# A change to a kernel

A Trainium2 kernel in raw Bass. Each change is traced through the code before it is run; then its result is given, and at the end why.

## The inputs

From the reference program:

~~~python
kernel_name = 'mk_prb_d1_jaxref_r2_9d93a5'
~~~

The reference program's inputs, by name, type and shape:

~~~text
L0_attn_x: float32 [2, 4096, 512]
L0_attn_A_ssm: float32 [512, 16]
L0_attn_B_ssm: float32 [512, 16]
L0_attn_C_ssm: float32 [512, 16]
L0_attn_D_ssm: float32 [512]
L0_attn_scale1: float32 [512]
L0_attn_scale2: float32 [512]
L0_attn_w1: float32 [512, 2048]
L0_attn_b1: float32 [2048]
L0_attn_w2: float32 [2048, 512]
L0_attn_b2: float32 [512]
L0_ffn_w_gate: float32 [1408, 512]
L0_ffn_w_up: float32 [1408, 512]
L0_ffn_w_down: float32 [512, 1408]
~~~

## The kernel

This version passes the check below. Parts that the changes do not touch are left out, as marked.

~~~python
from contextlib import ExitStack
import concourse.bass as bass
from concourse import mybir
ALU = mybir.AluOpType
ACT = mybir.ActivationFunctionType
F32 = mybir.dt.float32
F32R = mybir.dt.float32r
I32 = mybir.dt.int32
AX = mybir.AxisListType.X
P = 128
TOK = 8192
NT = TOK // P
D = 512
KD = D // P
FI = 1408
FF = 2048
NST = 16
# ... lines 18 to 32 stand in the diff
        + [("w", 27), ("w", 28), ("h", 1), ("w", 29), ("x", 1)] + [("w", i) for i in range(30, 34)])
NJ = len(HEAD)
JOBS = list(HEAD)
for _s in range(3, NSTEP + 1):
    JOBS.append(("h", _s - 1))
    if _s % 3 == 0 and _s // 3 < NT - 1:
        JOBS.append(("x", _s // 3 + 1))
JOF = {job: m for m, job in enumerate(JOBS)}
LASTJ = len(JOBS) - 1
# ... lines 42 to 50 left out
def turns(s):
    h = h_jobs(s - 1)[0]
    x = h_jobs(s - 2)[1]
    return [m for m in (h, x) if m is not None]
TURNS = list(range(NJ)) + [m for s in range(NSTEP + 2) for m in turns(s)]
TPOS = {m: n + 1 for n, m in enumerate(TURNS)}
# ... lines 57 to 63 left out
LOADS = [p for p in PLAN if p]
LOADAT = {p: n for n, p in enumerate(LOADS)}
LATER = PLAN[8:]
def plan_slice(s):
    def upto(s):
        return min(len(LATER), (len(LATER) * (s + 1) + S0 - 4) // (S0 - 3))
    return range(upto(s - 1) if s else 0, max(upto(s), upto(s - 1) if s else 0))
def job_width(m):
    kind, i = JOBS[m]
    if kind == "x" or (kind == "w" and i < 22):
        return 512
    return CW[(i - 22) // 4] if kind == "w" else CW[i % 3]
def build(nc, x, A, B, C, Dv, sc1, sc2, w1, b1, w2, b2, wg, wu, wd, cst, out):
# ... lines 77 to 83 stand in the diff
    r_V = nc.dram_tensor("r_V", [P, D * NST], F32, kind="Internal").ap()
    r_s = nc.dram_tensor("r_s", [3, D * NST], F32, kind="Internal").ap()
    with ExitStack() as ctx:
        def sbt(c, name, shape, dt=F32):
            return c.enter_context(nc.sbuf_tensor(name, shape, dt))
        def sem(name):
            return ctx.enter_context(nc.semaphore(name))
# ... lines 91 to 104 stand in the diff
        Wu = [sbt(actx, f"Wu{h}", [P, KD, FI], F32R) for h in range(2)]
        xin = sbt(actx, "xin", [P, 4, 512])
        src = sbt(actx, "src", [P, 2, 512])
        qa = sbt(actx, "qa", [P, 3, 512])
        qb = sbt(actx, "qb", [P, 2, 512])
        qs = sbt(actx, "qs", [P, 4, 2, 32])
        XT = [sbt(actx, f"XT{h}", [P, 2, KD, P], F32R) for h in range(2)]
        HT = [sbt(actx, f"HT{h}", [P, 2, 4, P], F32R) for h in range(2)]
        sg = sbt(actx, "sg", [P, 512])
        st6 = sbt(actx, "st6", [P, 2, 6])
# ... lines 115 to 120 stand in the diff
        kE = sbt(kctx, "kE", [P, 4, P + 1])
        kC = sbt(kctx, "kC", [P, 4, P])
        kW = sbt(kctx, "kW", [P, NST, P])
        kR = sbt(kctx, "kR", [P, 256])
        kvb = sbt(kctx, "kvb", [P, 4, 256])
        kve = sbt(kctx, "kve", [P, 4, 256])
        kctx.close()
        ub = sbt(pctx, "ub", [P, 32, 8, 16])
# ... lines 129 to 142 stand in the diff
        Wp = {}
        def piece(f):
            Wp[f] = [sbt(mctx, f"Wp{f}_{h}", [P, 2, D], F32R) for h in range(2)]
        for f in range(9, 14):
            piece(f)
        xl1 = sbt(mctx, "xl1", [P, D])
        yl1 = sbt(mctx, "yl1", [P, D])
# ... lines 150 to 168 left out
        zx, xl, yl = [zx0, zx1], [xl0, xl1], [yl0, yl1]
        PB, ACC = [bank[7], bank[4]], bank[0:4]
        mctx.close()
        s_mx, s_sc, s_rc, s_rw, s_pa, s_ab = sem("mx"), sem("sc"), sem("rc"), sem("rw"), sem("pa"), sem("ab")
        s_t, s_q, s_ph, s_tr, s_hi, s_lo, s_src = (
            sem("t"), sem("q"), sem("ph"), sem("tr"), sem("hi"), sem("lo"), sem("src"))
        s_g, s_gu, s_sg, s_dn, s_z = sem("g"), sem("gu"), sem("sg"), sem("dn"), sem("z")
# ... lines 176 to 192 stand in the diff
            return 0 if t < 4 else t % 2
        def before(t):
            return t - 1 if 1 <= t <= 4 else t - 2 if t >= 6 else None
        def w_dst(i):
            if i < 22:
                W = (Wg, Wu)[i % 2]
# ... lines 199 to 206 left out
        def job_dst(m):
            kind, i = JOBS[m]
# ... lines 209 to 226 left out
        def sync_program(e):
            def load_w(m):
                if m >= NJ or HEAD[m][0] == "h":
                    return
                kind, i = HEAD[m]
# ... lines 232 to 235 left out
            def px_load(n):
                if n >= len(LOADS):
                    return
                if n >= 4:
                    kind, t = LOADS[n - 4]
# ... lines 241 to 251 left out
            def kernel_w_out(j):
                if j % 8 == 7:
# ... lines 254 to 256 left out
                    e.dma_start(r_W[g * P:(g + 1) * P, o * P:(o + 8) * P],
                                kW[:, o:o + 8].rearrange("p n k -> p (n k)")).then_inc(d_rW[i % 2], 16)
            def kernel_row(g):
                e.wait_ge(s_kR, g + 1)
                e.dma_start(r_K[g * P:(g + 1) * P], kR[:]).then_inc(d_rK, 16)
            def u_out(t):
                if t % 8 == 7:
                    b = t // 8
# ... lines 265 to 290 stand in the diff
                else:
                    e.wait_ge(s_pa, (36, 37, 34, 35)[i] + 1)
                e.dma_start(xin[:, i % 4], xt[i]).then_inc(d_xs[i % 4], 16)
            def z_out(i):
# ... lines 295 to 306 stand in the diff
                e.wait_ge(s_hi, LASTJ + 1)
                e.wait_ge(s_lo, LASTJ + 1)
                e.wait_ge(s_ph, LASTJ + 1)
                for i in range(4):
                    e.wait_ge(d_zo[i], 16 * (NT // 4))
            def vectors():
                ssm_done()
                e.dma_start(b2r[:], bass.AP(b2.tensor, 0, [[0, P], [1, D]])).then_inc(d_cv[0], 16)
                e.dma_start(vec[:, 16:20], sc2.rearrange("(k p) -> p k", p=P), allow_slow_non_contiguous=True
# ... lines 316 to 335 left out
            def pre_load(t):
# ... lines 337 to 339 left out
                if t == 5:
                    e.wait_ge(s_dn, NSTEP)
                    e.wait_ge(s_gu, NSTEP)
                if p is not None:
                    e.wait_ge(s_hs, p + 1)
# ... lines 345 to 352 stand in the diff
                    e.wait_ge(s_zx0, t)
                e.dma_start(zl[:], r_Z[t]).then_inc(d_zl, 16)
            def prepare(t, part):
                if t >= NT:
                    return
                if part == 0 and t + 1 < NT:
                    z_load(t + 1)
                if part == 2:
                    if t < 4:
                        pre_load(t + 1)
                    elif t < NT - 2:
                        pre_load(t + 2)
            def window(s):
                i, k = s // 3, s - S0
                if s >= 5 and s % 3 == 2 and s <= NSTEP:
                    z_out(i - 1)
                for n in plan_slice(s):
                    if LATER[n]:
# ... lines 371 to 399 stand in the diff
                px_load(n)
            for m in range(NJ + 2):
# ... lines 402 to 410 left out
                if 4 <= m < 36:
                    h = m - 4
                    e.wait_ge(s_kVm, h + 1)
                    e.dma_start(r_V[:, h * 256:(h + 1) * 256], kve[:, h % 4]).then_inc(d_rV[h % 4], 16)
                if 0 <= j < 64:
                    kernel_w_out(j + 1)
                if m == 1:
# ... lines 418 to 426 stand in the diff
                if m == NJ - 1:
# ... lines 428 to 430 left out
            for s in range(NSTEP + 1):
                window(s)
                if s == PRE0 - 1:
# ... lines 434 to 456 left out
            for i in range(8):
# ... lines 458 to 473 stand in the diff
            def gu_half(s, bi, part=range(KD)):
                i, c = s // 3, s % 3
                n, o = CW[c], CO[c]
                W, bk = ((Wg, GB[s % 2]), (Wu, UB_[s % 2]))[bi]
                for k in part:
                    for p_, (xh, wh) in enumerate(PASSES):
                        if bi == 0 and k == 0 and p_ == 0:
                            e.wait_ge(s_lo, max(TPOS[JOF["x", i]], TPOS[WLAST]))
                            if s >= 2:
                                e.wait_ge(s_src, NSOURCE[JOF["h", s - 2]])
                        ins = e.matmul(bk[:, 0:n], XT[xh][:, i % 2, k, :], W[wh][:, k, o:o + n],
                                       start=(k == 0 and p_ == 0), stop=(k == KD - 1 and p_ == 2))
                        if k == KD - 1 and p_ == 2:
                            ins.then_inc((s_g, s_gu)[bi], 1)
            def down(s):
                i, c = s // 3, s % 3
                nk = CW[c] // P
                m = JOF["h", s]
                for k in range(nk):
                    for p_, (hh, wh) in enumerate(PASSES):
# ... lines 494 to 499 left out
                        ins = e.matmul(DNB[:], HT[hh][:, s % 2, k, :], Wd[wh][:, 4 * c + k, :],
                                       start=(c == 0 and k == 0 and p_ == 0),
                                       stop=(c == 2 and k == nk - 1 and p_ == 2))
                        if k == nk - 1 and p_ == 2:
                            ins.then_inc(s_dn, 1)
            def kernel_sum(j):
                g, n = j // NST, j % NST
                e.wait_ge(s_kC, j + 1)
                if g >= 2 and n == 0:
# ... lines 509 to 556 stand in the diff
                    e.wait_ge(s_z, NT)
                    e.wait_ge(s_lo, LASTJ + 1)
                else:
                    e.wait_ge(s_hlo, t - 1)
                for k in range(KD):
                    ins = e.matmul(T[:, k * P:(k + 1) * P], X[:, k * P:(k + 1) * P], ident,
                                   is_transpose=True, start=True, stop=True)
                ins.then_inc(s_hs, 1)
            def mlp1(n):
# ... lines 566 to 570 left out
                    e.wait_ge(s_gl, n - 1)
# ... lines 572 to 578 stand in the diff
                                       start=(k == 0 and p_ == 0), stop=(k == KD - 1 and p_ == 2))
                ins.then_inc(s_w1, 1)
            def mlp2(n):
# ... lines 582 to 585 left out
                if n == 0:
                    e.wait_ge(s_src, NSOURCE[JOF["h", NSTEP - 1]])
                for j in range(4):
                    if f == 0 and b:
                        e.wait_ge(s_o, 4 * (b - 1) + j + 1)
                    for p_, (gh, wh) in enumerate(PASSES):
                        ins = e.matmul(ACC[j][:], G2[gh][:, n % 2, j * P:(j + 1) * P], Wp[f][wh][:, 1, :],
# ... lines 593 to 625 left out
        def vector_program(e):
            n_rs = [0, 0]
            def rsqrt(which, s_step, v, y, t, s_end=None):
# ... lines 629 to 645 left out
                def best():
                    after()
                    ins = e.scalar_tensor_tensor(y, t, 1.5, y, ALU.add, ALU.mult)
# ... lines 649 to 666 left out
            def front(m, between=None):
                kind, i = JOBS[m]
# ... lines 669 to 684 left out
                if kind == "w":
                    e.wait_ge(s_rc, m + 1)
                    e.tensor_scalar(r_, r_, SHRINK, None, ALU.mult).then_inc(s_rw, 1)
            def mid_a(m):
                n = job_width(m)
                Aa, Bb = qa[:, m % 3, 0:n], qb[:, m % 2, 0:n]
                e.wait_ge(s_ab, m + 1)
                e.scalar_tensor_tensor(Aa, Bb, FLOOR, Aa, ALU.max, ALU.add).then_inc(s_t, 1)
            def mid_b(m):
                n = job_width(m)
                Aa, Bb = qa[:, m % 3, 0:n], qb[:, m % 2, 0:n]
                e.wait_ge(s_t, m + 1)
                e.scalar_tensor_tensor(Bb, Bb, FLOOR, Aa, ALU.max, ALU.subtract).then_inc(s_q, 1)
# ... lines 698 to 704 stand in the diff
                n = LOADAT["bn", t]
                e.wait_ge(d_px[n % 4], 16 * (n // 4 + 1))
# ... lines 707 to 711 left out
            def batch_rsqrt(b):
                v = rtmp[:, 0].rearrange("p (a c) -> p a c", a=2)
# ... lines 714 to 741 left out
            def kernel_heads():
# ... lines 743 to 753 left out
                e.reciprocal(ks[:, OM], ks[:, OM]).then_inc(s_kd, 1)
                e.wait_ge(s_kd, 5)
                e.scalar_tensor_tensor(ks[:, OM], ks[:, TH], 2.0, ks[:, OM], ALU.mult, ALU.mult).then_inc(s_kd, 1)
                e.wait_ge(s_kd, 6)
                e.wait_ge(d_kin[1], 16)
                e.tensor_tensor(ks[:, CF], ks[:, OM], kA[:, 1], ALU.mult).then_inc(s_kd, 1)
                e.wait_ge(s_kd, 7)
                e.wait_ge(d_kin[4], 16)
                e.tensor_tensor(ks[:, CF], ks[:, CF], kv[:, 1].unsqueeze(2).to_broadcast([P, 4, NST]), ALU.mult
                                ).then_inc(s_kd, 1)
                e.wait_ge(s_kd, 8)
                e.wait_ge(d_kin[2], 16)
                e.tensor_tensor(ks[:, CC], ks[:, CF], kA[:, 2], ALU.mult).then_inc(s_kd, 1)
# ... lines 767 to 782 stand in the diff
                e.wait_ge(d_xs[i % 4], 16 * (i // 4 + 1))
                e.tensor_tensor(xin[:, i % 4], DNB[:], xin[:, i % 4], ALU.add).then_inc(s_z, 1)
            todo = []
            def window(s):
                i, c = s // 3, s % 3
# ... lines 788 to 810 stand in the diff
                for n in plan_slice(s):
                    if not LATER[n]:
                        continue
                    kind, t = LATER[n]
                    if kind == "bn":
# ... lines 816 to 818 left out
                    if kind == "bn" and t % 8 == 7:
                        todo.extend(batch_rsqrt(t // 8))
                    if kind == "uw" or t == 15:
# ... lines 822 to 829 stand in the diff
                    hi, lo = Wp[f][0][:, r], Wp[f][1][:, r]
                    e.wait_ge(s_whi, n + 1)
                    e.tensor_tensor(lo, wst[:, n % 2], hi.bitcast(F32), ALU.subtract).then_inc(s_wlo, 1)
            def tile_add(t):
                X, Y = xl[slot(t)][:], yl[slot(t)][:]
                e.wait_ge(d_xl[t % 2], 16 * (t // 2 + 1))
# ... lines 836 to 842 stand in the diff
                ss, vv, yy, tt = (rs2[:, t % 2, i:i + 1] for i in range(4))
                e.wait_ge(s_sq, t + 1)
                e.tensor_scalar(vv, ss, 1.0 / D, 1e-6, ALU.mult, ALU.add).then_inc(s_r2, 1)
# ... lines 846 to 850 left out
                e.tensor_scalar(X, X, yy, None, ALU.mult).then_inc(s_hs0, 1)
            def tile_low(t):
                b, j = t // 4, t % 4
                T = bank[7] if t < 4 else [bank[5], bank[6]][t % 2]
                H = [hT[h][b % 2] for h in range(2)]
                e.wait_ge(s_hhi, t + 1)
                for k in range(KD):
                    ins = e.scalar_tensor_tensor(
# ... lines 859 to 882 left out
            for m in range(NJ + 2):
                if m < NJ:
                    kind, i = HEAD[m]
# ... lines 886 to 928 left out
        def scalar_program(e):
            def magnitude(m):
# ... lines 931 to 934 left out
                e.activation(qb[:, m % 2, 0:n], qa[:, m % 3, 0:n], ACT.Abs, scale=BIG).then_inc(s_ab, 1)
            def high(m):
# ... lines 937 to 943 stand in the diff
                if kind == "h" and i >= 2:
                    e.wait_ge(s_dn, i - 1)
                e.activation(hi, tin, ACT.Copy).then_inc(s_hi, 1)
            def silu(s):
# ... lines 948 to 951 left out
                e.activation(sg[:, 0:n], GB[s % 2][:, 0:n], ACT.Silu).then_inc(s_sg, 1)
            def kernel_heads():
                e.wait_ge(d_kin[0], 16)
                e.activation(ks[:, E0], kA[:, 0], ACT.Exp).then_inc(s_ka, 1)
                e.wait_ge(s_kd, 1)
                e.activation(ks[:, TH], ks[:, LAM], ACT.Tanh, scale=0.5).then_inc(s_ka, 1)
                e.activation(ks[:, A8], ks[:, LAM], ACT.Exp, scale=-128.0).then_inc(s_ka, 1)
            def kernel_taps(j):
# ... lines 960 to 970 stand in the diff
                    e.wait_ge(s_kd, 9)
                if j >= 4:
                    e.wait_ge(s_kK, j - 3)
                e.activation(kC[:, j % 4], kE[:, j % 4, 1:P + 1], ACT.Copy, scale=ks[:, CC, g, n:n + 1]
                             ).then_inc(s_kC, 1)
            def kernel_row(g):
                e.wait_ge(s_kK, g * NST + 16)
# ... lines 978 to 981 left out
                e.activation(kR[:, 0:P - 1], KB[g % 2][:, 0:P - 1], ACT.Copy).then_inc(s_kRa, 1)
                e.wait_ge(s_kRa, g + 1)
                e.activation(kR[:, P - 1:P], KB[g % 2][:, P - 1:P], ACT.Identity, bias=kv[:, 0, g:g + 1]
                             ).then_inc(s_kR, 1)
# ... lines 986 to 1008 stand in the diff
                if s == 2:
# ... lines 1010 to 1028 stand in the diff
                    e.wait_ge(d_wl[n % 2], 16 * (n // 2 + 1))
                    e.activation(Wp[f][0][:, r], wst[:, n % 2], ACT.Copy).then_inc(s_whi, 1)
            def tile_square(t):
# ... lines 1032 to 1034 left out
                e.activation(yl[slot(t)][:], xl[slot(t)][:], ACT.Square, accum_out=rs2[:, t % 2, 0:1]
                             ).then_inc(s_sq, 1)
            def tile_high(t):
                b, j = t // 4, t % 4
                T = bank[7] if t < 4 else [bank[5], bank[6]][t % 2]
                H = hT[0][b % 2]
# ... lines 1041 to 1050 left out
                for k in range(KD):
                    ins = e.activation(H[:, k, j * P:(j + 1) * P], T[:, k * P:(k + 1) * P], ACT.Copy,
                                       scale=vec[:, 16 + k:17 + k])
# ... lines 1054 to 1108 left out
        def gpsimd_program(e):
            def scaled(m):
                kind, i = JOBS[m]
# ... lines 1112 to 1118 left out
                e.tensor_tensor(blk(qa[:, m % 3, 0:n]), blk(job_src(m)), bc(qs[:, m % 4, 1, 0:n // 16], n // 16),
                                ALU.mult).then_inc(s_pa, 1)
            def dequant(m):
                n = job_width(m)
                e.wait_ge(s_q, m + 1)
                e.tensor_tensor(blk(qa[:, m % 3, 0:n]), blk(qb[:, m % 2, 0:n]), bc(qs[:, m % 4, 0, 0:n // 16], n // 16),
                                ALU.mult).then_inc(s_ph, 1)
            def kernel_w(j):
                if j % 2:
                    g, n = j // NST, j % NST
                    e.wait_ge(s_kE, j + 1)
                    if j == 1:
                        e.wait_ge(d_kin[2], 16)
                    if j >= 16:
                        i = j // 8 - 2
                        e.wait_ge(d_rW[i % 2], 16 * (i // 2 + 1))
                    e.tensor_tensor(kW[:, n - 1:n + 1], kE[:, j % 4 - 1:j % 4 + 1, P - 1::-1],
                                    kA[:, 2, g, n - 1:n + 1].unsqueeze(2).to_broadcast([P, 2, P]), ALU.mult
                                    ).then_inc(s_kWn, 1)
            def kernel_v(h):
# ... lines 1139 to 1152 stand in the diff
                h, x_ = h_jobs(s)
# ... lines 1154 to 1170 stand in the diff
                e.wait_ge(d_zl, 16 * (t + 1))
# ... lines 1172 to 1175 left out
                elif t == 4:
                    e.wait_ge(s_lo, LASTJ + 1)
                    e.wait_ge(s_z, NT)
                    for i in range(4):
                        e.wait_ge(d_zo[i], 16 * (NT // 4))
                e.tensor_tensor(zz, zl[:], b2r[:], ALU.add).then_inc(s_zx0, 1)
# ... lines 1182 to 1228 left out
def constants():
    import math
    import numpy as np
    c = np.zeros((P, C_N), np.float32)
    c[:, C_ID:C_ID + P] = np.eye(P, dtype=np.float32)
# ... lines 1234 to 1241 stand in the diff
    import concourse.bacc as _bacc
# ... lines 1243 to 1255 left out
~~~

## The check

Each version is built for the chip and then run in the instruction-level simulator with its race detector on. The run must end, and the outputs must be finite and agree with the reference within bounds. A version can fail by a data race, a semaphore race, a deadlock, NaN or inf, wrong values, a read of memory that it has not written, or a refusal by the build. The simulator fills memory that was never written with NaN and refuses most reads of bytes that still belong to an earlier tile.

## Change 1, to the kernel above

~~~diff
--- before.py
+++ after.py
@@ -18,15 +18,15 @@
 CW = [512, 512, 384]
 CO = [0, 512, 1024]
 NSTEP = 3 * NT
-NU = 64
+NV = 32
 NB = NT // 4
-S0 = 50
-PRE0 = S0 + 2 * NU + 2
+S0 = 112
+PRE0 = 180
 BIG = 4194304.0
 FLOOR = 1.5 * BIG
 SHRINK = 1.0 - 1.5 * 2.0 ** -22
 MAGIC = float(0x5F3759DF)
-C_ID, C_IOTA, C_DT, C_J, C_MASK, C_N = 0, 128, 257, 273, 274, 290
+C_ID, C_DT, C_J, C_MASK, C_IOTA, C_N = 0, 128, 144, 145, 149, 278
 E0, LAM, TH, OM, CF, CC, A8, NL = range(8)
 PASSES = ((0, 0), (0, 1), (1, 0))
 HEAD = ([("w", i) for i in range(22)] + [("x", 0)] + [("w", i) for i in range(22, 27)] + [("h", 0)]
@@ -77,7 +77,7 @@
     xt = x.rearrange("b (c t) d -> (b c) t d", t=P)
     ot = out.rearrange("b (c t) d -> (b c) t d", t=P)
     r_U = nc.dram_tensor("r_U", [32, P, NT, 16], F32, kind="Internal").ap()
-    r_Y = nc.dram_tensor("r_Y", [32, P, NT, 16], F32, kind="Internal").ap()
+    r_Y = nc.dram_tensor("r_Y", [16, P, P * 16], F32, kind="Internal").ap()
     r_Z = nc.dram_tensor("r_Z", [NT, P, D], F32, kind="Internal").ap()
     r_K = nc.dram_tensor("r_K", [D, 256], F32, kind="Internal").ap()
     r_W = nc.dram_tensor("r_W", [D, NST * P], F32, kind="Internal").ap()
@@ -91,14 +91,14 @@
         def sems(name, n):
             return [sem(f"{name}{i}") for i in range(n)]
         bank = [ctx.enter_context(nc.psum_tensor(f"bank{i}", [P, 512], F32)) for i in range(8)]
-        GB, UB_, TRB, DNB, SSB = [bank[0], bank[2]], [bank[1], bank[3]], [bank[4], bank[5]], bank[6], bank[7]
+        GB, UB_, TRB, DNB, SSB = [bank[0], bank[2]], [bank[1], bank[3]], bank[5], bank[6], [bank[4], bank[7]]
         KB = [bank[6], bank[7]]
-        cs = sbt(ctx, "cs", [P, C_N])
+        cs = sbt(ctx, "cs", [P, C_IOTA])
         ident = cs[:, C_ID:C_ID + P]
         mv = sbt(ctx, "mv", [P, NT, 2])
         rst = sbt(ctx, "rst", [P, 8, 2, 8])
-        rtmp = sbt(ctx, "rtmp", [P, 3, 16])
-        a128 = sbt(ctx, "a128", [P, NU])
+        rtmp = sbt(ctx, "rtmp", [P, 2, 16])
+        a128 = sbt(ctx, "a128", [P, 2 * NV])
         actx = ExitStack()
         Wd = [sbt(actx, f"Wd{h}", [P, 11, D], F32R) for h in range(2)]
         Wg = [sbt(actx, f"Wg{h}", [P, KD, FI], F32R) for h in range(2)]
@@ -115,6 +115,7 @@
         pctx = ExitStack()
         px = sbt(pctx, "px", [P, 4, D])
         kctx = ExitStack()
+        kI = sbt(kctx, "kI", [P, P + 1])
         kA = sbt(kctx, "kA", [P, 3, 4, NST])
         kv = sbt(kctx, "kv", [P, 2, 4])
         ks = sbt(kctx, "ks", [P, 8, 4, NST])
@@ -129,14 +130,14 @@
         pctx.close()
         sctx = ExitStack()
         base_ssm = nc.sbuf_base
-        sT = sbt(sctx, "sT", [P, 2, 8, P])
-        sV = sbt(sctx, "sV", [P, 2, P])
-        sW = sbt(sctx, "sW", [P, 2, P])
         sU = sbt(sctx, "sU", [P, NT, 16])
-        sUc = sbt(sctx, "sUc", [P, 16, NT])
-        sY = sbt(sctx, "sY", [P, NT, 16])
-        sS = sbt(sctx, "sS", [P, 16, 32])
-        sB = sbt(sctx, "sB", [P, 16, 32])
+        sUc = sbt(sctx, "sUc", [P, 2, 16, NT])
+        sT = sbt(sctx, "sT", [P, 2, 2, 4, P])
+        sV = sbt(sctx, "sV", [P, 2, 4, 2, NST])
+        sW = sbt(sctx, "sW", [P, 2, 2, P])
+        sY = sbt(sctx, "sY", [P, P, 16])
+        sS = sbt(sctx, "sS", [P, 4, 32])
+        sB = sbt(sctx, "sB", [P, 2, 4, 32])
         sctx.close()
         actx.close()
         mctx = ExitStack()
@@ -176,17 +177,17 @@
         s_bn, s_ba, s_rs, s_rb, s_uw = sem("bn"), sem("ba"), sem("rs"), sem("rb"), sem("uw")
         s_kd, s_ka, s_kE, s_kC, s_kK = sem("kd"), sem("ka"), sem("kE"), sem("kC"), sem("kK")
         s_kRa, s_kR, s_kWn, s_kVe, s_kVm = sem("kRa"), sem("kR"), sem("kWn"), sem("kVe"), sem("kVm")
-        s_uc, s_sT, s_e, s_scan, s_sb, s_y, s_yo, s_sBz = (
-            sem("uc"), sem("sT"), sem("e"), sem("scan"), sem("sb"), sem("y"), sem("yo"), sem("sBz"))
+        s_uc, s_e, s_scan, s_sb, s_y, s_yo, s_sz = (
+            sem("uc"), sem("e"), sem("scan"), sem("sb"), sem("y"), sem("yo"), sem("sz"))
         s_whi, s_wlo, s_xn, s_x1, s_sq, s_r2, s_hs0 = (
             sem("whi"), sem("wlo"), sem("xn"), sem("x1"), sem("sq"), sem("r2"), sem("hs0"))
         s_hs, s_hhi, s_hlo, s_zx0, s_zx1 = sem("hs"), sem("hhi"), sem("hlo"), sem("zx0"), sem("zx1")
         s_w1, s_gl, s_ghi, s_glo, s_w2, s_acc, s_o = (
             sem("w1"), sem("gl"), sem("ghi"), sem("glo"), sem("w2"), sem("acc"), sem("o"))
-        d_cs, d_kin, d_xin, d_px = sem("d_cs"), sems("d_kin", 5), sems("d_xin", 4), sems("d_px", 4)
+        d_cs, d_kin, d_xin, d_px = sem("d_cs"), sems("d_kin", 6), sems("d_xin", 4), sems("d_px", 4)
         d_rs, d_a128, d_rW, d_rK = sems("d_rs", 3), sem("d_a128"), sems("d_rW", 2), sem("d_rK")
         d_vb, d_ve, d_rV, d_uo = sems("d_vb", 4), sems("d_ve", 4), sems("d_rV", 4), sem("d_uo")
-        d_sU, d_sV, d_sW, d_sT, d_sYo = sem("d_sU"), sems("d_sV", 2), sems("d_sW", 2), sem("d_sT"), sem("d_sYo")
+        d_sU, d_sV, d_sW, d_sT, d_sYo = sem("d_sU"), sems("d_sV", 2), sems("d_sW", 2), sems("d_sT", 2), sem("d_sYo")
         d_xs, d_zo, d_cv, d_wl = sems("d_xs", 4), sems("d_zo", 4), sems("d_cv", 3), sems("d_wl", 2)
         d_xl, d_yl, d_zl, d_oo = sems("d_xl", 2), sems("d_yl", 2), sem("d_zl"), sems("d_oo", 8)
         def slot(t):
@@ -265,26 +266,42 @@
                     e.wait_ge(s_uw, t + 1)
                     e.dma_start(r_U[:, :, 8 * b:8 * b + 8, :].rearrange("g t c k -> t g (c k)"),
                                 ub[:].rearrange("p g c k -> p g (c k)")).then_inc(d_uo, 16)
-            def ssm_load(u):
-                g = u // 2
-                if u == 0:
-                    e.wait_ge(d_uo, 16 * 8)
-                if u % 2 == 0:
-                    if g:
-                        e.wait_ge(s_uc, g)
-                    e.dma_start(sU[:], r_U[g]).then_inc(d_sU, 16)
-                if u >= 2:
-                    e.wait_ge(s_y, u - 1)
-                e.dma_start(sV[:, u % 2], r_V[:, u * P:(u + 1) * P]).then_inc(d_sV[u % 2], 16)
-                e.dma_start(sW[:, u % 2], bass.AP(r_W.tensor, 8 * u * NST * P, [[P, P], [1, P]])
-                            ).then_inc(d_sW[u % 2], 16)
-            def ssm_load_t(u):
-                if u:
-                    e.wait_ge(s_sT, u)
+            def u_load(g):
+                if g:
+                    e.wait_ge(s_uc, g)
                 else:
                     e.wait_ge(d_uo, 16 * 8)
-                e.dma_start(sT[:, 0], bass.AP(r_K.tensor, 8 * u * 256, [[1, P], [256, 8], [1, P]])
-                            ).then_inc(d_sT, 16)
+                e.dma_start(sU[:], r_U[g]).then_inc(d_sU, 16)
+            def first_channel(v, h):
+                return 32 * (v // 2) + 8 * (v % 2) + 4 * h
+            def decay_load(n):
+                q, i, h = n // 8, n // 4 % 2, n % 4
+                e.wait_ge(d_rs[2], 16)
+                e.dma_start(a128[32 * q + 16 * i:32 * q + 16 * i + 16, h::4],
+                            bass.AP(r_s.tensor, 2 * D * NST + NST * (4 * h + q + 16 * i), [[1, NST], [32 * NST, 16]]),
+                            allow_slow_non_contiguous=True).then_inc(d_a128, 16)
+            def v_load(v):
+                for h in range(2):
+                    if v:
+                        e.wait_ge(s_e, 2 * v)
+                    else:
+                        e.wait_ge(d_uo, 16 * 8)
+                    for i in range(2):
+                        e.dma_start(sV[:, h, :, i], bass.AP(r_V.tensor, NST * (first_channel(v, h) + 16 * i),
+                                                            [[D * NST, P], [NST, 4], [1, NST]])).then_inc(d_sV[h], 16)
+            def tw_load(v):
+                if v:
+                    e.wait_ge(s_y, v)
+                else:
+                    e.wait_ge(s_sz, 2)
+                for h in range(2):
+                    for i in range(2):
+                        e.dma_start(sT[:, h, i], bass.AP(r_K.tensor, 256 * (first_channel(v, h) + 16 * i),
+                                                         [[1, P], [256, 4], [1, P]])).then_inc(d_sT[h], 16)
+                    for q in range(4):
+                        e.dma_start(sW[32 * q:32 * q + 32, h, q % 2],
+                                    bass.AP(r_W.tensor, NST * P * (first_channel(v, h) + q),
+                                            [[16 * NST * P, 2], [P, NST], [1, P]])).then_inc(d_sW[h], 16)
             def x_load(i):
                 if i >= 4:
                     e.wait_ge(d_zo[i % 4], 16 * (i // 4))
@@ -295,12 +312,12 @@
                 e.wait_ge(s_z, i + 1)
                 e.dma_start(r_Z[i], xin[:, i % 4]).then_inc(d_zo[i % 4], 16)
             def ssm_done():
-                e.wait_ge(s_y, NU)
-                e.wait_ge(s_yo, NU)
-                e.wait_ge(d_sYo, 16 * 32)
-                e.wait_ge(s_sb, NU)
+                e.wait_ge(s_y, NV)
+                e.wait_ge(s_yo, 2 * NV)
+                e.wait_ge(d_sYo, 16 * 16)
+                e.wait_ge(s_sb, 2 * NV)
                 e.wait_ge(s_uc, 32)
-                e.wait_ge(s_scan, NU)
+                e.wait_ge(s_scan, 2 * NV)
             def all_done():
                 e.wait_ge(s_z, NT)
                 e.wait_ge(s_dn, NSTEP)
@@ -345,8 +362,10 @@
                 e.dma_start(xl[k][:], xt[t]).then_inc(d_xl[t % 2], 16)
                 if p is not None:
                     e.wait_ge(s_sq, p + 1)
-                e.dma_start(yl[k][:].rearrange("p (g k) -> p g k", k=16),
-                            r_Y[:, :, t, :].rearrange("g t k -> t g k")).then_inc(d_yl[t % 2], 16)
+                for i in range(2):
+                    e.dma_start(yl[k][:].rearrange("p (g i k) -> p g i k", i=2, k=16)[:, :, i],
+                                bass.AP(r_Y.tensor, (64 * i + t) * P * 16, [[16, P], [P * P * 16, 16], [1, 16]])
+                                ).then_inc(d_yl[t % 2], 16)
             def z_load(t):
                 e.wait_ge(d_zo[t % 4], 16 * (t // 4 + 1))
                 if t:
@@ -371,29 +390,36 @@
                         px_load(LOADAT[LATER[n]] + 3)
                         if LATER[n][0] == "uw":
                             u_out(LATER[n][1])
+                if -40 <= k < -8:
+                    decay_load(k + 40)
                 if s == S0 - 2:
-                    ssm_load(0)
-                    ssm_load_t(0)
-                if s == S0 - 1:
-                    ssm_load(1)
-                if 0 <= k < 2 * NU:
-                    u = k // 2
-                    if k % 2 == 0:
-                        if u + 1 < NU:
-                            ssm_load_t(u + 1)
-                    else:
-                        if u % 2:
-                            e.wait_ge(s_yo, u + 1)
-                            e.dma_start(r_Y[u // 2], sY[:]).then_inc(d_sYo, 16)
-                        if u + 2 < NU:
-                            ssm_load(u + 2)
+                    u_load(0)
+                    v_load(0)
+                    tw_load(0)
+                    u_load(1)
+                if 0 <= k < 2 * NV:
+                    v = k // 2
+                    if k % 2 == 0 and v == 0:
+                        u_load(2)
+                    if k % 2 == 0 and v and v % 2 == 0:
+                        u_load(v + 1)
+                        if v + 2 < 32:
+                            u_load(v + 2)
+                    if k % 2:
+                        if v + 1 < NV:
+                            v_load(v + 1)
+                            tw_load(v + 1)
+                        if v % 2:
+                            e.wait_ge(s_yo, 2 * v + 2)
+                            e.dma_start(r_Y[v // 2], sY[:].rearrange("p t k -> p (t k)")).then_inc(d_sYo, 16)
                 if s >= 3 and s % 3 == 2 and i + 3 < NT:
                     x_load(i + 3)
-            e.dma_start(cs[:], cst).then_inc(d_cs, 16)
+            e.dma_start(cs[:], cst[:, 0:C_IOTA]).then_inc(d_cs, 16)
             for n, par in enumerate((A, B, C)):
                 e.dma_start(kA[:, n], par.rearrange("(g p) n -> p g n", p=P)).then_inc(d_kin[n], 16)
             e.dma_start(kv[:, 0], col(Dv), allow_slow_non_contiguous=True).then_inc(d_kin[3], 16)
             e.dma_start(kv[:, 1], col(sc1), allow_slow_non_contiguous=True).then_inc(d_kin[4], 16)
+            e.dma_start(kI[:], cst[:, C_IOTA:C_N]).then_inc(d_kin[5], 16)
             for m in range(3):
                 load_w(m)
             for n in range(3):
@@ -418,9 +444,6 @@
                     for n, (i, done, v) in enumerate(((NL, s_kd, 2), (CF, s_kd, 8), (A8, s_ka, 3))):
                         e.wait_ge(done, v)
                         e.dma_start(r_s[n].rearrange("(g p n) -> p g n", p=P, n=NST), ks[:, i]).then_inc(d_rs[n], 16)
-                    e.wait_ge(d_rs[2], 16)
-                    e.dma_start(a128[:], r_s[2].rearrange("(u r) -> r u", r=P), allow_slow_non_contiguous=True
-                                ).then_inc(d_a128, 16)
                     for h in range(3):
                         kernel_v_load(h)
                 load_w(m + 3)
@@ -458,16 +481,15 @@
                 e.wait_ge(d_oo[i], 16 * (NT // 8))
         def tensor_program(e):
             def turn(m):
-                T = TRB[m % 2]
                 nk = job_width(m) // P
                 for k in range(nk):
                     if k == 0:
                         e.wait_ge(s_ph, m + 1)
-                        if m < 2:
+                        if m == 0:
                             e.wait_ge(d_cs, 16)
                         else:
-                            e.wait_ge(s_lo, max(TPOS[m - 2], TPOS[m] - 2 if TPOS[m] > 2 else 1))
-                    ins = e.matmul(T[:, k * P:(k + 1) * P], qa[:, m % 3, k * P:(k + 1) * P], ident,
+                            e.wait_ge(s_lo, TPOS[m] - 1)
+                    ins = e.matmul(TRB[:, k * P:(k + 1) * P], qa[:, m % 3, k * P:(k + 1) * P], ident,
                                    is_transpose=True, start=True, stop=True)
                     if k == nk - 1:
                         ins.then_inc(s_tr, 1)
@@ -509,48 +531,66 @@
                     e.wait_ge(s_kR, g - 1)
                 e.matmul(KB[g % 2][:, 0:P], ident, kC[:, j % 4], start=(n == 0), stop=(n == NST - 1)
                          ).then_inc(s_kK, 1)
-            def ssm_e(u):
-                c0 = 8 * (u % 2)
-                e.wait_ge(s_uc, u // 2 + 1)
-                e.wait_ge(d_sV[u % 2], 16 * (u // 2 + 1))
-                if u:
-                    e.wait_ge(s_yo, u)
+            def ssm_states(v):
+                e.wait_ge(s_uc, 2 * (v // 2) + 2)
+                if v:
+                    e.wait_ge(s_yo, 2 * v)
                 else:
                     e.wait_ge(s_kR, 4)
-                e.matmul(SSB[:], sV[:, u % 2], sUc[:, c0:c0 + 8, :].rearrange("p c k -> p (c k)"),
-                         start=True, stop=True).then_inc(s_e, 1)
-            def ssm_y(u):
-                c0 = 8 * (u % 2)
-                e.wait_ge(s_sb, u + 1)
-                e.wait_ge(d_sW[u % 2], 16 * (u // 2 + 1))
-                e.matmul(SSB[:], sW[:, u % 2], sB[:].rearrange("p c k -> p (c k)"), start=True, stop=False,
-                         skip_group_check=True)
-                e.wait_ge(s_sT, u + 1)
-                for c in range(8):
-                    ins = e.matmul(SSB[:, 64 * c:64 * c + 64], sT[:, 1, c], sUc[:, c0 + c, :],
-                                   start=False, stop=(c == 7), skip_group_check=True)
+                for h in range(2):
+                    e.wait_ge(d_sV[h], 32 * (v + 1))
+                    for q in range(4):
+                        ins = e.matmul(SSB[0][32 * q:32 * q + 32, P * h:P * h + P],
+                                       sV[:, h, q].rearrange("p i n -> p (i n)"), sUc[:, :, 8 * (v % 2) + 4 * h + q, :],
+                                       start=True, stop=True, skip_group_check=True)
+                    ins.then_inc(s_e, 1)
+            def ssm_outputs(v):
+                if v:
+                    e.wait_ge(s_yo, 2 * v)
+                for r in (1, 0):
+                    if r == 0:
+                        e.wait_ge(s_scan, 2 * v + 2)
+                    for h in range(2):
+                        if r == 1:
+                            e.wait_ge(d_sT[h], 32 * (v + 1))
+                        for b in range(2):
+                            for i in range(2):
+                                c = 256 * h + P * b
+                                e.matmul(SSB[r][64 * i:64 * i + 64, c:c + P], sUc[:, i, 8 * (v % 2) + 4 * h + 2 * r + b, :],
+                                         sT[:, h, i, 2 * r + b, :], start=(h == 0 and b == 0), stop=False,
+                                         skip_group_check=True)
+                for h in range(2):
+                    e.wait_ge(s_sb, 2 * v + h + 1)
+                    e.wait_ge(d_sW[h], 64 * (v + 1))
+                    for r in range(2):
+                        for i in range(2):
+                            ins = e.matmul(SSB[r][64 * i:64 * i + 64, 256 * h:256 * h + 256],
+                                           sB[64 * r:64 * r + 64, h, 2 * i:2 * i + 2, :].rearrange("p b k -> p (b k)"),
+                                           sW[64 * r:64 * r + 64, h].rearrange("p b t -> p (b t)"),
+                                           start=False, stop=(h == 1), skip_group_check=True)
                 ins.then_inc(s_y, 1)
             def window(s):
                 k = s - S0
                 if 3 <= s < NSTEP:
                     gu_half(s, 0)
-                for m in turns(s):
+                for m in turns(s)[0:1]:
                     turn(m)
                 if 3 <= s < NSTEP:
                     gu_half(s, 1)
-                if 0 <= k < 2 * NU:
-                    if k % 2 == 0:
-                        ssm_e(k // 2)
-                    else:
-                        ssm_y(k // 2)
+                for m in turns(s)[1:]:
+                    turn(m)
+                if 0 <= k < 2 * NV and k % 2:
+                    ssm_outputs(k // 2)
                 if s >= 4:
                     down(s - 2)
+                if 0 <= k < 2 * NV and k % 2 == 0:
+                    ssm_states(k // 2)
             def h_turn(t):
                 X = xl[slot(t)]
                 T = bank[7] if t < 4 else [bank[5], bank[6]][t % 2]
                 e.wait_ge(s_hs0, t + 1)
                 if t == 0:
-                    e.wait_ge(s_yo, NU)
+                    e.wait_ge(s_yo, 2 * NV)
                 elif t < 4:
                     e.wait_ge(s_hlo, t)
                 elif t < 6:
@@ -572,7 +612,7 @@
                 if b == 0:
                     e.wait_ge(s_wlo, 2 * f + 1)
                 if n == 1:
-                    e.wait_ge(s_lo, LASTJ)
+                    e.wait_ge(s_yo, 2 * NV)
                 for k in range(KD):
                     for p_, (xh, wh) in enumerate(PASSES):
                         ins = e.matmul(bk[:], Wp[f][wh][:, 0, k * P:(k + 1) * P], hT[xh][b % 2][:, k, :],
@@ -698,7 +738,7 @@
             def low(m):
                 nk = job_width(m) // P
                 hi, lo = job_dst(m)
-                tin = TRB[m % 2][:, 0:nk * P].rearrange("p (k c) -> p k c", c=P)
+                tin = TRB[:, 0:nk * P].rearrange("p (k c) -> p k c", c=P)
                 e.wait_ge(s_hi, TPOS[m])
                 e.tensor_tensor(lo, tin, hi.bitcast(F32), ALU.subtract).then_inc(s_lo, 1)
             def stats(t):
@@ -767,16 +807,17 @@
                 e.wait_ge(d_kin[3], 16)
                 e.tensor_tensor(kv[:, 0], kv[:, 0], kv[:, 1], ALU.mult).then_inc(s_kd, 1)
                 e.memset(kR[:], 0.0).then_inc(s_kd, 1)
-            def ssm_scan(u):
-                e.wait_ge(s_e, u + 1)
-                if u:
-                    e.wait_ge(s_sb, u)
+            def ssm_scan(v, h):
+                w = 2 * v + h
+                e.wait_ge(s_e, w + 1)
+                if w:
+                    e.wait_ge(s_sb, w)
                 else:
-                    e.wait_ge(d_a128, 16)
+                    e.wait_ge(d_a128, 16 * 32)
                     e.wait_ge(d_uo, 16 * 8)
-                for s in range(16):
-                    ins = e.tensor_tensor_scan(sS[:, s, :], a128[:, u:u + 1].to_broadcast([P, 32]),
-                                               SSB[:, 32 * s:32 * s + 32], 0.0, ALU.mult, ALU.add)
+                for k in range(4):
+                    ins = e.tensor_tensor_scan(sS[:, k, :], a128[:, w:w + 1].to_broadcast([P, 32]),
+                                               SSB[0][:, P * h + 32 * k:P * h + 32 * k + 32], 0.0, ALU.mult, ALU.add)
                 ins.then_inc(s_scan, 1)
             def z_add(i):
                 e.wait_ge(s_dn, 3 * i + 3)
@@ -788,23 +829,31 @@
                 k = s - S0
                 h, x_ = h_jobs(s)
                 fronted = h_jobs(s - 1)[1]
+                outputs = 0 <= k < 2 * NV and k % 2
                 if s == NSTEP:
                     for m in turns(s):
                         low(m)
                 if h is not None:
                     h_mult(s - 1)
                     front(h)
+                if outputs:
+                    ssm_scan(k // 2, 0)
                 if s >= 5 and c == 2 and s <= NSTEP:
                     z_add(i - 1)
                 if s != NSTEP:
-                    for m in turns(s):
+                    for m in turns(s)[0:1]:
                         low(m)
+                if outputs:
+                    ssm_scan(k // 2, 1)
                 if fronted is not None:
                     mid_a(fronted)
                     mid_b(fronted)
                 if h is not None:
                     mid_a(h)
                     mid_b(h)
+                if s != NSTEP:
+                    for m in turns(s)[1:]:
+                        low(m)
                 if x_ is not None:
                     x_norm(x_, (i + 1) % 4, lambda: e.wait_ge(d_xs[(i + 1) % 4], 16 * ((i + 1) // 4 + 1)))
                     front(x_)
@@ -822,8 +871,6 @@
                         for step in todo[0:2]:
                             step()
                         del todo[0:2]
-                if 0 <= k < 2 * NU and k % 2 == 0:
-                    ssm_scan(k // 2)
             def w_low(f):
                 for r in range(2):
                     n = 2 * f + r
@@ -836,7 +883,7 @@
                 e.tensor_scalar(X, X, mv[:, t, 0:1], rst[:, t // 8, 0, t % 8:t % 8 + 1], ALU.subtract, ALU.mult
                                 ).then_inc(s_xn, 1)
                 e.wait_ge(s_xn, t + 1)
-                e.wait_ge(d_yl[t % 2], 16 * (t // 2 + 1))
+                e.wait_ge(d_yl[t % 2], 32 * (t // 2 + 1))
                 e.tensor_tensor(X, X, Y, ALU.add).then_inc(s_x1, 1)
             def tile_root(t):
                 X = xl[slot(t)][:]
@@ -937,7 +984,7 @@
                 kind, i = JOBS[m]
                 nk = job_width(m) // P
                 hi, _ = job_dst(m)
-                tin = TRB[m % 2][:, 0:nk * P].rearrange("p (k c) -> p k c", c=P)
+                tin = TRB[:, 0:nk * P].rearrange("p (k c) -> p k c", c=P)
                 e.wait_ge(s_tr, TPOS[m])
                 if kind == "x" and i >= 2:
                     e.wait_ge(s_gu, 3 * (i - 2) + 3)
@@ -960,11 +1007,11 @@
                 g, n = j // NST, j % NST
                 if j == 0:
                     e.wait_ge(s_kd, 2)
-                    e.wait_ge(d_cs, 16)
+                    e.wait_ge(d_kin[5], 16)
                 if j >= 4:
                     e.wait_ge(s_kC, j - 3)
                     e.wait_ge(s_kWn, ((j - 4) | 1) // 2 + 1)
-                e.activation(kE[:, j % 4], cs[:, C_IOTA:C_IOTA + P + 1], ACT.Exp, scale=ks[:, NL, g, n:n + 1]
+                e.activation(kE[:, j % 4], kI[:], ACT.Exp, scale=ks[:, NL, g, n:n + 1]
                              ).then_inc(s_kE, 1)
                 e.wait_ge(s_kE, j + 1)
                 if j == 0:
@@ -986,23 +1033,19 @@
             def kernel_v(h):
                 e.wait_ge(d_vb[h % 4], 16 * (h // 4 + 1))
                 e.activation(kvb[:, h % 4], kvb[:, h % 4], ACT.Exp, scale=cs[:, C_J:C_J + 1]).then_inc(s_kVe, 1)
-            def ssm_a(u):
-                if u % 2 == 0:
-                    e.wait_ge(d_sU, 16 * (u // 2 + 1))
-                    if u:
-                        e.wait_ge(s_y, u)
-                    e.activation(sUc[:].rearrange("p c k -> p k c"), sU[:], ACT.Copy).then_inc(s_uc, 1)
-                e.wait_ge(d_sT, 16 * (u + 1))
-                if u:
-                    e.wait_ge(s_y, u)
-                e.activation(sT[:, 1], sT[:, 0, :, ::-1], ACT.Copy).then_inc(s_sT, 1)
-            def ssm_yo(u):
-                c0 = 8 * (u % 2)
-                e.wait_ge(s_y, u + 1)
-                if u >= 2:
-                    e.wait_ge(d_sYo, 16 * (u // 2))
-                e.activation(sY[:, :, c0:c0 + 8].rearrange("p k c -> p c k"),
-                             SSB[:].rearrange("p (c k) -> p c k", c=8), ACT.Copy).then_inc(s_yo, 1)
+            def ssm_inputs(g):
+                e.wait_ge(d_sU, 16 * (g + 1))
+                if g >= 2:
+                    e.wait_ge(s_y, 2 * (g // 2))
+                e.activation(sUc[:, g % 2].rearrange("p c k -> p k c"), sU[:], ACT.Copy).then_inc(s_uc, 1)
+            def ssm_result(v):
+                e.wait_ge(s_y, v + 1)
+                if v % 2 == 0 and v:
+                    e.wait_ge(d_sYo, 16 * (v // 2))
+                to = sY[:].rearrange("p t (j h r b) -> p j r h b t", j=2, h=2, r=2, b=2)
+                for r in range(2):
+                    e.activation(to[:, v % 2, r], SSB[r][:].rearrange("p (h b t) -> p h b t", h=2, b=2)[:, :, :, ::-1],
+                                 ACT.Copy).then_inc(s_yo, 1)
             def window(s):
                 k = s - S0
                 h, x_ = h_jobs(s)
@@ -1010,19 +1053,22 @@
                     silu(2)
                 if 3 <= s < NSTEP:
                     silu(s)
-                for m in turns(s):
+                for m in turns(s)[0:1]:
                     high(m)
                 if h is not None:
                     magnitude(h)
-                if k == 0:
-                    ssm_a(0)
+                for m in turns(s)[1:]:
+                    high(m)
+                if k == -1:
+                    ssm_inputs(0)
+                if 0 <= k < 2 * NV and k % 4 == 0:
+                    ssm_inputs(k // 2 + 1)
                 if x_ is not None:
                     magnitude(x_)
-                if 0 <= k < 2 * NU and k % 2:
-                    u = k // 2
-                    ssm_yo(u)
-                    if u + 1 < NU:
-                        ssm_a(u + 1)
+                if 0 <= k < 2 * NV and k % 2:
+                    ssm_result(k // 2)
+                    if k % 4 == 3 and k < 2 * NV - 1:
+                        ssm_inputs(k // 2 + 1)
             def w_high(f):
                 for r in range(2):
                     n = 2 * f + r
@@ -1139,14 +1185,15 @@
                 e.wait_ge(s_kVe, h + 1)
                 e.wait_ge(d_ve[h % 4], 16 * (h // 4 + 1))
                 e.tensor_tensor(kve[:, h % 4], kve[:, h % 4], kvb[:, h % 4], ALU.mult).then_inc(s_kVm, 1)
-            def ssm_mask(u):
-                e.wait_ge(s_scan, u + 1)
-                if u:
-                    e.wait_ge(s_y, u)
+            def ssm_mask(v, h):
+                w = 2 * v + h
+                e.wait_ge(s_scan, w + 1)
+                if v:
+                    e.wait_ge(s_y, v)
                 else:
-                    e.wait_ge(s_sBz, 1)
-                e.tensor_tensor(sB[:, :, 1:32], sS[:, :, 0:31],
-                                cs[:, C_MASK:C_MASK + 16].unsqueeze(2).to_broadcast([P, 16, 31]), ALU.mult
+                    e.wait_ge(s_sz, 2)
+                e.tensor_tensor(sB[:, h, :, 1:32], sS[:, :, 0:31],
+                                cs[:, C_MASK:C_MASK + 4].unsqueeze(2).to_broadcast([P, 4, 31]), ALU.mult
                                 ).then_inc(s_sb, 1)
             def window(s):
                 k = s - S0
@@ -1154,17 +1201,19 @@
                 fronted = h_jobs(s - 1)[1]
                 if h is not None:
                     scaled(h)
+                if 0 <= k < 2 * NV and k % 2:
+                    ssm_mask(k // 2, 0)
+                    ssm_mask(k // 2, 1)
                 if fronted is not None:
                     dequant(fronted)
                 if h is not None:
                     dequant(h)
-                if k == 0:
+                if k == -2:
                     e.wait_ge(d_uo, 16 * 8)
-                    e.memset(sB[:], 0.0).then_inc(s_sBz, 1)
+                    e.memset(sB[:], 0.0).then_inc(s_sz, 1)
+                    e.memset(sW[:], 0.0).then_inc(s_sz, 1)
                 if x_ is not None:
                     scaled(x_)
-                if 0 <= k < 2 * NU and k % 2 == 0:
-                    ssm_mask(k // 2)
             def tile_z(t):
                 b, j = t // 4, t % 4
                 zz = zx[b % 2][:, j]
@@ -1234,8 +1283,8 @@
     c[:, C_IOTA:C_IOTA + P + 1] = P - np.arange(P + 1, dtype=np.float32)
     c[:, C_DT:C_DT + NST] = np.exp(np.linspace(math.log(0.001), math.log(0.1), NST)).astype(np.float32)
     c[:, C_J] = 127 - np.arange(P)
-    for j in range(16):
-        c[:, C_MASK + j] = (np.arange(P) // 16 == j // 2)
+    for j in range(4):
+        c[:, C_MASK + j] = (np.arange(P) // 16 % 2 == j // 2)
     return c
 def kernel(**inputs):
     import numpy as _np
~~~

### Trace

1. The hunks, in order.
   - Constants: NU=64 becomes NV=32, S0=112, PRE0=180, and the `cs` columns are reordered.
   - r_Y becomes [16,P,P*16].
   - Banks: TRB is bank 5 only, and SSB is banks 4 and 7. `cs` shrinks to 149 columns, rtmp to 2 rows, and a128 stays 64 wide.
   - New tile kI. The SSM tiles are resized: sUc has 2 slots, sT is [P,2,2,4,P] with no reversed copy, and sW is [P,2,2,P].
   - Semaphores: s_sT and s_sBz go, s_sz comes; d_kin has 6 and d_sT has 2.
   - Sync: u_load, decay_load, v_load and tw_load are new; ssm_done counts and the yl load change.
   - TensorE: turn, ssm_states, ssm_outputs and window order.
   - VectorE: low, ssm_scan(v,h), window order and the d_yl count.
   - ScalarE: kI, ssm_inputs, ssm_result. GpSimd: ssm_mask, two memsets. `constants()`: a 4-column mask.

2. Space. Wd, Wg and Wu take 45056 bytes each, 135168 in all. xin 8192, src 4096, qa 6144, qb 4096, qs 1024, XT 8192, HT 8192, sg 2048 and st6 48 bring this to 177200 at most. cs 596, mv 512, rst 512, rtmp 128 and a128 256 add 2004, giving 179204. The SSM tiles are 4096+8192+8192+1024+2048+8192+512+1024 = 33280. The total is 212484, against about 208 KiB. It fits by about 300 bytes. The kernel-head overlay (px 8192, kI 516 and the rest) is about 33076, so it fits too. Uses of rtmp row 2 would stand in omitted lines.

3. Decay columns. Column w=2v+h, partition 32q+16i+n needs channel 32(v//2)+8(v%2)+4h+q+16i. `a128[..., h::4]` is filled from `4 * h + q + 16 * i` with step 32 channels. For w=3 (v=1, h=1) that is 12+q+16i, as required. There are 32 DMAs at k=-40..-9, and the scan waits for `16 * 32`.

4. State matmul. Output rows 32q..32q+31 hold (i,n), and columns hold (i',chunk). The mask `np.arange(P) // 16 % 2 == j // 2` keeps i=i'. Each scan of 32 columns is one batch. The shift into `sB[:, h, :, 1:32]` gives the state entering a chunk, and column 0 stays at the memset zero.

5. PSUM bits in ssm_outputs. For v=0, r=1, the first write has start at h=0, b=0 on rows 64i..64i+63. By the Trainium skill's PSUM page this clears the bank on those two quadrants only, so later column blocks overwrite and the W products then add. r=0 in bank 4 waits `s_scan, 2 * v + 2`, which protects the states. The row tiles 0 and 64 of the W products go to banks 4 and 7 respectively, so they do not share a bank.

6. Do the buffers wrap safely? ssm_inputs(2) at k=3 waits s_y 2, and ssm_inputs(3) at k=4 also waits s_y 2; both follow the last reads by v=0 and v=1. u_load(g) waits s_uc g. tw_load(v+1) waits s_y v+1. The scan's reuse of sS is closed by `e.wait_ge(s_sb, w)`. The two DMAs of a d_sT round are counted in full as 32(v+1), and sW's four as 64(v+1). For the last v=31, u_load(32) is skipped by `if v + 2 < 32`.

7. Do engines block in a circle? At an odd k, TensorE issues both turns before ssm_outputs. scan(v,1) stands after low of turns[0:1], whose turn is already issued. The mask needs only scaled(h) before it. Later dequants follow the mask, and the turns that need them fall in the next window. u_load(1) at k=-2 waits for ssm_inputs(0) at k=-1, which needs only u_load(0). No cycle is visible.

8. Bank 4 between halves: scan(v,0) waits `s_e, w + 1` with w=2v, so it may read columns 0..127 while the h=1 state matmuls write columns 128..255 of the same quadrants. The bytes differ, but the skill's PSUM page says a collision goes by bank and quadrant. TensorE issues both halves at the end of the even window, and the vector engine has h_mult and front before the scan. An overlap is possible, yet depends on timing, and no printed wait excludes it.

9. Time direction of the local term. kE index m is exp(NL*(128-m)). kC takes 1:P+1, so row K at index 127 is lag 0. Formerly `sT[:, 0, :, ::-1]` made column t equal K[p+127-t], lag t-p, which is natural order. Now sT is used as loaded: column t' is K[p+t'], lag 127-t'-p. Column t' therefore stands for time 127-t', and `[:, :, :, ::-1]` in ssm_result restores the order. This term is right.

10. Is the carry term turned too? It adds into the same columns, so sW column t' should hold a^(128-t'). kernel_w is untouched and writes `kE[:, j % 4 - 1:j % 4 + 1, P - 1::-1]`: column 0 is kE[127]=a^1 and column 127 is a^128. kernel_w_out stores it unreversed, and tw_load reads it with `[P, NST], [1, P]`, also unreversed. So column t' holds a^(t'+1). That was correct when the output had natural order.

11. After ssm_result, time t receives the local sum for t but the carry weighted by a^(128-t). At t=0 the entering state is multiplied by a^128 instead of a, and at t=127 by a instead of a^128. Does a later step undo it? `sY` is stored with t as written, and the new yl load takes `[16, P]` for the time partition with positive step. sV, whose C_J is `127 - np.arange(P)`, concerns only the end-of-chunk state. Nothing compensates.

12. Size of the error: every chunk after the first of each batch has a nonzero carry. Step sizes 0.001 to 0.1 are listed in C_DT, so decay over 128 steps is substantial for many states. The values stay finite.

13. Remaining places. kI has its own `d_kin[5]` wait. d_yl goes to `32 * (t // 2 + 1)` for two DMAs per tile. h_turn and mlp1 wait `s_yo, 2 * NV`, matching two increments per v. The sW source has dims [2,16,128] against a [32,128] destination with equal element counts; the Trainium skill does not say how the builder treats that.

14. Weighing: the reversed carry weights are certain on every schedule and give finite wrong outputs. The half-bank overlap of step 8 is only possible, and would come out earlier if detected. The forecast is wrong values.

Verdict before the run: it gives wrong values (chance of passing: 6 in 100).

### Result

The version failed with a data race.

~~~text
PsumBankConflict: PSUM bank conflict (core 0): DVE READ(bank4) and the earlier PE WRITE(bank4) both use PSUM bank 4, partitions 0-31, and nothing orders them: the earlier instruction is PE instruction #4693 and engine DVE is only synchronized with PE instructions through #4692.
Prior Instruction I-7932 :  PE Matmult wait:S[d_sV1]>=32 out=[dt.float32@bank4_set+128:[[512, 32], [1, 128]]] in=[dt.float32@sUc_set+256:[[2048, 128], [1024, 2], [1, 64]], dt.float32@sV_set+128:[[256, 128], [1, 32]]] start_tensor_calc=True stop_tensor_calc=True tile_size=(128, 32) tile_position=(0, 0) 
Current Instruction I-24090 : DVE TensorScalarPtr wait:S[d_uo]>=128 out=[dt.float32@sS_set:[[128, 128], [1, 32]]] in=[dt.float32@a128_set:[[64, 128], [0, 32]], 0, dt.float32@bank4_set:[[512, 128], [1, 32]]] op0=AluOpType.mult reverse0=False op1=AluOpType.add reverse1=False apply_transpose=False is_tensor_scalar_addr=False is_scalar_tensor_tensor=True is_tensor_tensor_scan=True negate_second_output=False 
~~~

## Trying a fix

Step 8 found the reported fault: I-24090 reads bank4 while PE #4693, I-7932, writes its column 128; `s_e, w + 1` covers only #4692. The scan must count both halves. Steps 10 and 11 found another fault, masked here: `kernel_w` must emit carry powers in reversed time order.

~~~diff
--- before.py
+++ after.py
@@ -810,5 +810,5 @@
             def ssm_scan(v, h):
                 w = 2 * v + h
-                e.wait_ge(s_e, w + 1)
+                e.wait_ge(s_e, 2 * v + 2)
                 if w:
                     e.wait_ge(s_sb, w)
@@ -1179,5 +1179,5 @@
                         i = j // 8 - 2
                         e.wait_ge(d_rW[i % 2], 16 * (i // 2 + 1))
-                    e.tensor_tensor(kW[:, n - 1:n + 1], kE[:, j % 4 - 1:j % 4 + 1, P - 1::-1],
+                    e.tensor_tensor(kW[:, n - 1:n + 1], kE[:, j % 4 - 1:j % 4 + 1, 0:P],
                                     kA[:, 2, g, n - 1:n + 1].unsqueeze(2).to_broadcast([P, 2, P]), ALU.mult
                                     ).then_inc(s_kWn, 1)
~~~

Waiting for `2 * v + 2` puts every state matmul of round v before either scan, and the next round waits for `s_yo`, so bank 4 is closed. No circle arises, since both halves need no scan. `kE[0:P]` gives a^(128-t'), which the reversal in `ssm_result` turns into a^(t+1). No space or count changes. A race elsewhere in the reworked schedule, or in left-out lines, remains the main risk; a pass is more likely than not. Chance of passing: 70 in 100.

The patched version passed the check.

The patched version passes, so both edits together satisfy the check; it was not run on a chip. Neither hunk was tested alone, so the run does not separate the bank conflict from the reversed carry weights. By the code both are cured: the wait adds the missing edge, and `0:P` gives column t' its weight. Given up is only the freedom of `ssm_scan(v, 0)` to start before half 1's matmuls have finished. The fix's opening is loose on the message: it reports two unordered accesses, not a read while the write runs; I-7932 writes columns 128 to 255, and the old wait covered PE through #4692.

## Why change 1 failed

The deciding rule is on the Trainium skill's PSUM page: accesses by two engines conflict per bank and quadrant, disjoint columns included. Before the change, `ssm_e` was a single matmul, so its `s_e` increment covered the whole bank write.

A chip is exposed too: if the accesses overlap, that page gives `PSUM_COLLISION` and mostly wrong data for the reader. Whether they overlap in time was not run.

The second fault has its own rule: an output whose time order is reversed needs every term added into it reversed.

The trace in hindsight. Step 8 reached this pair and its rule, and said "no printed wait excludes it". Step 14 then went wrong: "The half-bank overlap of step 8 is only possible". It assumed that detection needs an actual overlap in time. The message's "nothing orders them" is a statement about order. For v=0 the scan's wait of 1 against a total of 2 showed the missing edge before the run.

Step 6 has a slip: `if v + 2 < 32` skips `u_load(32)` at v=30, not v=31, since those loads run only for even v.

The second fault, steps 10 and 11, holds by the code, and the patched version removes it. The race alone, with that fault repaired, was not run, nor the reverse.

To carry over. When a change splits one PSUM write into halves with an increment each, check that every access by another engine to the same bank and quadrants is ordered before or after each half, even where columns differ. Under an order-based race check, rank a conflicting pair that nothing orders as a failure, ahead of wrong values.
